# A change to a kernel

A Trainium2 kernel in Tile for eight cores. Each change is traced through the code before it is run; then its result is given, and at the end why.

## The inputs

From the reference program:

~~~python
kernel_name = 'mk_xattn_ffn_d1_seqx_r8_8ed88a'
~~~

The reference program's inputs, by name, type and shape, before any split over the cores:

~~~text
x: bfloat16 [8, 56, 128]
ctx_1024: bfloat16 [8, 1500, 128]
L0_xattn_Wq: bfloat16 [128, 1024]
L0_xattn_Wkv: bfloat16 [128, 2048]
L0_xattn_Wo: bfloat16 [1024, 128]
L0_xattn_g_in: bfloat16 [128]
L0_xattn_g_out: bfloat16 [128]
L0_xattn_null_kv: bfloat16 [2, 64]
L0_ffn_w_gate: bfloat16 [512, 128]
L0_ffn_w_up: bfloat16 [512, 128]
L0_ffn_w_down: bfloat16 [128, 512]
~~~

## The kernel

This version passes the check below. Lines that stand in the diff are not repeated here, as marked.

~~~python
# ... lines 1 to 307 stand in the diff
~~~

## The check

Each version is built for the chip and then run in the instruction-level simulator with its race detector on. The run must end, and the outputs must be finite and agree with the reference within bounds. A version can fail by a data race, a semaphore race, a deadlock, NaN or inf, wrong values, a read of memory that it has not written, or a refusal by the build. The simulator fills memory that was never written with NaN and refuses most reads of bytes that still belong to an earlier tile. Tile gives a tile its slot at its first write; tiles of one tag take their slots in the order in which the code first writes them, while other ready work may be reordered; a deadlock over slots is found when the kernel is built.

## Change 1, to the kernel above

~~~diff
--- before.py
+++ after.py
@@ -1,307 +1,424 @@
-import numpy as np
-import ml_dtypes
 import concourse.bass as bass
 from concourse import mybir
+from concourse.masks import make_identity
 BF = mybir.dt.bfloat16
+F16 = mybir.dt.float16
 F32 = mybir.dt.float32
 ALU = mybir.AluOpType
 ACTF = mybir.ActivationFunctionType
 AX = mybir.AxisListType
-MAGIC = 12582912.0
+ET = mybir.EngineType
 N = 56
 R = 896
-SPLIT = 512
+CUT = 512
+ORDER = (1, 2, 3, 4, 5, 0)
+ROUND16 = 1536.0
+DMIN = 1e-5 * (1e-5 ** 0.5)
 def input_shard_spec():
     b = ("core_a", "core_b", "hbm")
     return {"x": (b, None, None), "ctx_1024": (b, None, None)}
-def _consts():
-    c = np.zeros((128, 1544), np.float32)
-    c[:, 0:128] = np.eye(128)
-    for g in range(7):
-        for p in range(128):
-            c[p, 128 + g * 56 + (g * 128 + p) % 56] = 1.0
-    for t in range(8):
-        for p in range(128):
-            c[p, 520 + t * 16 + 2 * t + p // 64] = 1.0
-    for r in range(896):
-        c[r // 56, 648 + r] = 1.0
-    return c.astype(ml_dtypes.bfloat16)
 def kernel(tc, ins, outs):
     nc = tc.nc
-    out = outs[0]
+    with tc.sbuf_pool(name="sb", bufs=1) as sb, tc.psum_pool(name="ps", bufs=1) as ps:
+        with tc.manual_schedule(engines={ET.PE, ET.DVE, ET.Activation, ET.Pool, ET.SP}):
+            _body(tc, nc, sb, ps, ins, outs[0])
+def _body(tc, nc, sb, ps, ins, out):
+    pe, dve, act, pool, sp = nc.tensor, nc.vector, nc.scalar, nc.gpsimd, nc.sync
     x, ctx = ins["x"], ins["ctx_1024"]
-    cst = nc.inline_tensor(_consts(), name="cst_tab")
-    with tc.sbuf_pool(name="sb", bufs=1) as sb, tc.psum_pool(name="ps", bufs=1) as ps:
-        def T(shape, dt, name):
-            return sb.tile(shape, dt, name=name)
-        xs = T([N, 128], BF, "xs")
-        nc.sync.dma_start(out=xs[:], in_=x[0, :, :])
-        consts = T([128, 1544], BF, "consts")
-        nc.scalar.dma_start(out=consts[:], in_=cst[:, :])
-        ident = consts[:, 0:128]
-        wk = T([128, 1024], BF, "wk")
-        nc.sync.dma_start(out=wk[:], in_=ins["L0_xattn_Wkv"][:, 0:1024])
-        ctxs = T([128, 12, 128], BF, "ctxs")
-        nc.scalar.dma_start(out=ctxs[0:125], in_=ctx[0].rearrange("(p t) d -> p t d", t=12))
-        wq = T([128, 1024], BF, "wq")
-        nc.sync.dma_start(out=wq[:], in_=ins["L0_xattn_Wq"][:, :])
-        nk2 = T([128, 2], BF, "nk2")
-        gin = T([128, 1], BF, "gin")
-        with nc.allow_non_contiguous_dma(reason="small"):
-            nc.gpsimd.dma_start(out=gin[:], in_=ins["L0_xattn_g_in"].rearrange("(p o) -> p o", o=1))
-            nc.gpsimd.dma_start(out=nk2[0:64], in_=ins["L0_xattn_null_kv"].rearrange("j p -> p j"))
-            nc.gpsimd.dma_start(out=nk2[64:128], in_=ins["L0_xattn_null_kv"].rearrange("j p -> p j"))
-        wv = T([128, 1024], BF, "wv")
-        nc.sync.dma_start(out=wv[:], in_=ins["L0_xattn_Wkv"][:, 1024:2048])
-        wo = T([128, 8, 128], BF, "wo")
-        nc.scalar.dma_start(out=wo[:], in_=ins["L0_xattn_Wo"].rearrange("(t p) d -> p t d", p=128))
-        wf = T([128, 3, 512], BF, "wf")
-        nc.sync.dma_start(out=wf[:, 0, :], in_=ins["L0_ffn_w_gate"].rearrange("(p j) d -> p (j d)", j=4))
-        nc.scalar.dma_start(out=wf[:, 1, :], in_=ins["L0_ffn_w_up"].rearrange("(p j) d -> p (j d)", j=4))
-        nc.sync.dma_start(out=wf[:, 2, :], in_=ins["L0_ffn_w_down"][:, :])
-        gout = T([N, 128], BF, "gout")
-        nc.scalar.dma_start(out=gout[:], in_=ins["L0_xattn_g_out"][None, :].broadcast_to([N, 128]))
-        mhalf = T([128, 1], F32, "mhalf")
-        nc.gpsimd.memset(mhalf[:], -0.5)
-        onesf = T([128, 128], F32, "onesf")
-        nc.gpsimd.memset(onesf[:], 1.0)
-        def rsqrt(dst, src):
-            nc.gpsimd.tensor_tensor(dst, src, mhalf[0:N], op=ALU.pow)
-        def stats(src, nm):
-            st = T([N, 6], F32, nm + "st")
-            nc.vector.bn_stats(st[:], src)
-            mv = T([N, 2], F32, nm + "mv")
-            nc.vector.bn_aggr(mv[:], st[:])
-            return mv
-        mx = T([N, 1], F32, "mx")
-        nc.vector.reduce_max(mx[:], xs[:], axis=AX.X)
-        mv = stats(xs[:], "l1")
-        dd = T([N, 1], F32, "dd")
-        nc.vector.tensor_tensor(dd[:], mx[:], mv[:, 0:1], op=ALU.subtract)
-        nc.vector.tensor_scalar(dd[:], dd[:], dd[:], 1e-5, op0=ALU.mult, op1=ALU.mult)
-        nc.vector.tensor_tensor(dd[:], dd[:], mv[:, 1:2], op=ALU.add)
-        rs1 = T([N, 1], F32, "rs1")
-        rsqrt(rs1[:], dd[:])
-        yb = T([N, 128], BF, "yb")
-        nc.vector.tensor_scalar(yb[:], xs[:], mv[:, 0:1], rs1[:], op0=ALU.subtract, op1=ALU.mult)
-        psS = [ps.tile([128, 2, 512], F32, name=f"psS{i}") for i in range(2)]
-        psA = [ps.tile([128, 512], F32, name=f"psA{i}") for i in range(3)]
-        psM = ps.tile([128, 512], F32, name="psM")
-        def bank_bf(t):
-            return t.bitcast(BF)
-        wkT = T([128, 8, 128], BF, "wkT")
-        tb = psA[0][:].bitcast(BF)
-        for t in range(8):
-            nc.tensor.transpose(tb[:, t * 128:(t + 1) * 128], wk[:, t * 128:(t + 1) * 128], ident)
-        nc.vector.tensor_copy(wkT[:].rearrange("p t d -> p (t d)"), tb[:, 0:1024])
-        ctxT = T([128, 12, 128], BF, "ctxT")
-        nc.gpsimd.memset(ctxT[:, :, 125:128], 0.0)
-        ctxa = T([128, 12, 130], BF, "ctxa")
-        nc.gpsimd.memset(ctxa[:, :, 128:129], 1.0)
-        nc.gpsimd.memset(ctxa[96:128, 0, 0:128], 0.0)
-        nc.vector.tensor_copy(ctxa[:, 0, 129:130], ident[:, 125:126])
-        nc.vector.tensor_copy(ctxa[0:125, :, 0:128], ctxs[0:125])
-        for hlf, bank in ((0, psA[1]), (1, psA[2])):
-            tb = bank[:].bitcast(BF)
-            for t in range(6):
-                nc.tensor.transpose(tb[:, t * 128:t * 128 + 125], ctxs[0:125, hlf * 6 + t, :], ident[0:125, 0:125])
-            nc.vector.tensor_copy(ctxT[:, hlf * 6:hlf * 6 + 6, 0:125],
-                                  tb[:, 0:768].rearrange("p (t k) -> p t k", k=128)[:, :, 0:125])
-        tb = psM[:].bitcast(BF)
-        nc.tensor.transpose(tb[:, 0:N], yb[:], ident[0:N, 0:N])
-        ginf = T([128, 1], F32, "ginf")
-        nc.vector.tensor_copy(ginf[:], gin[:])
-        yT = T([128, N], BF, "yT")
-        nc.vector.tensor_scalar(yT[:], tb[:, 0:N], ginf[:], None, op0=ALU.mult)
-        qps = psS[0]
-        for t in range(8):
-            nc.tensor.matmul(qps[:, 0, t * 56:(t + 1) * 56], lhsT=wq[:, t * 128:(t + 1) * 128], rhs=yT[:],
-                             start=True, stop=True)
-        qbd = T([128, 8, 2, 56], BF, "qbd")
-        nc.gpsimd.memset(qbd[0:64, :, 1, :], 0.0)
-        nc.gpsimd.memset(qbd[64:128, :, 0, :], 0.0)
-        qv = qps[:, 0, 0:448].rearrange("p (t n) -> p t n", n=56)
-        nc.vector.tensor_copy(qbd[0:64, :, 0, :], qv[0:64])
-        nc.scalar.copy(qbd[64:128, :, 1, :], qv[64:128])
-        qflat = qbd[:].rearrange("p t j n -> p (t j n)")
-        k0c = T([128, 128], BF, "k0c")
-        nc.gpsimd.memset(k0c[:], 0.0)
-        nc.vector.tensor_copy(k0c[:, 125:126], nk2[:, 0:1])
-        qp = T([128, R], BF, "qp")
-        qpp = psS[1]
-        for t in range(8):
-            nc.tensor.matmul(qpp[:, t // 4, (t % 4) * 112:(t % 4 + 1) * 112], lhsT=wkT[:, t, :],
-                             rhs=qflat[:, t * 112:(t + 1) * 112], start=True, stop=True)
-        nc.vector.tensor_copy(qp[:, 0:448], qpp[:, 0, 0:448])
-        nc.scalar.copy(qp[:, 448:896], qpp[:, 1, 0:448])
-        sums = T([128, 3], F32, "sums")
-        junk = T([128, 512], BF, "junk")
+    Wq, Wkv, Wo = ins["L0_xattn_Wq"], ins["L0_xattn_Wkv"], ins["L0_xattn_Wo"]
+    nkv = ins["L0_xattn_null_kv"]
+    def T(shape, dt, name):
+        return sb.tile(shape, dt, name=name)
+    xs = T([N, 128], BF, "xs")
+    gB = T([N, 128], BF, "gB")
+    goB = T([N, 128], BF, "goB")
+    wq = T([128, 1024], BF, "wq")
+    wk = T([128, 1024], BF, "wk")
+    wv = T([128, 1024], BF, "wv")
+    wo = T([128, 8, 128], BF, "wo")
+    ctxs = T([128, 12, 128], BF, "ctxs")
+    wf = T([128, 3, 512], BF, "wf")
+    cview = ctx[0].rearrange("(p t) d -> p t d", t=12)
+    H1 = 640
+    sp.dma_start(out=xs[:], in_=x[0, :, :])
+    act.dma_start(out=gB[:], in_=ins["L0_xattn_g_in"][None, :].broadcast_to([N, 128]))
+    sp.dma_start(out=wq[:, 0:H1], in_=Wq[:, 0:H1])
+    act.dma_start(out=wk[:, 0:H1], in_=Wkv[:, 0:H1])
+    sp.dma_start(out=ctxs[0:125, 0:6, :], in_=cview[:, 0:6, :])
+    act.dma_start(out=ctxs[0:125, 6:12, :], in_=cview[:, 6:12, :])
+    sp.dma_start(out=wq[:, H1:1024], in_=Wq[:, H1:1024])
+    act.dma_start(out=wk[:, H1:1024], in_=Wkv[:, H1:1024])
+    act.preload_act_table(ACTF.Exp)
+    sp.dma_start(out=wv[:], in_=Wkv[:, 1024:2048])
+    sp.dma_start(out=wo[:], in_=Wo.rearrange("(t p) d -> p t d", p=128))
+    sp.dma_start(out=wf[:, 0, :], in_=ins["L0_ffn_w_gate"].rearrange("(p j) d -> p (j d)", j=4))
+    sp.dma_start(out=wf[:, 1, :], in_=ins["L0_ffn_w_up"].rearrange("(p j) d -> p (j d)", j=4))
+    sp.dma_start(out=wf[:, 2, :], in_=ins["L0_ffn_w_down"][:, :])
+    sp.dma_start(out=goB[:], in_=ins["L0_xattn_g_out"][None, :].broadcast_to([N, 128]))
+    warm = T([128, 512], BF, "warm")
+    dve.memset(warm[:], 0.0)
+    ident = T([128, 128], BF, "ident")
+    make_identity(nc, ident[:])
+    k0c = T([128, 128], BF, "k0c")
+    pool.memset(k0c[:], 0.0)
+    nvB = T([128, 128], BF, "nvB")
+    with nc.allow_non_contiguous_dma(reason="64 element column"):
+        pool.dma_start(out=k0c[0:64, 125:126], in_=nkv[0, :].rearrange("(p o) -> p o", o=1))
+        pool.dma_start(out=k0c[64:128, 125:126], in_=nkv[0, :].rearrange("(p o) -> p o", o=1))
+    for j in range(2):
+        pool.dma_start(out=nvB[:, j * 64:(j + 1) * 64], in_=nkv[1:2, :].broadcast_to([128, 64]))
+    mhalf = T([128, 1], F32, "mhalf")
+    pool.memset(mhalf[:], -0.5)
+    onesf = T([128, 128], F32, "onesf")
+    pool.memset(onesf[:], 1.0)
+    qbd = T([128, 8, 2, 56], BF, "qbd")
+    pool.memset(qbd[0:64, :, 1, :], 0.0)
+    pool.memset(qbd[64:128, :, 0, :], 0.0)
+    ctxT = T([128, 12, 128], BF, "ctxT")
+    pool.memset(ctxT[:, :, 125:128], 0.0)
+    ctxa = T([128, 12, 130], BF, "ctxa")
+    pool.memset(ctxa[:, :, 128:130], 1.0)
+    pool.memset(ctxa[96:128, 0, 0:128], 0.0)
+    hT = T([128, 64], BF, "hT")
+    pool.memset(hT[:], 0.0)
+    sc = T([128, 8], F32, "sc")
+    pool.memset(sc[:], 1.0)
+    OT = T([128, 8 * 56 + 72], BF, "OT")
+    pool.memset(OT[:, 448:520], 0.0)
+    ident16 = T([128, 128], F16, "ident16")
+    psS = [ps.tile([128, 2, 512], F32, name=f"psS{i}") for i in range(2)]
+    psA = [ps.tile([128, 512], F32, name=f"psA{i}") for i in range(3)]
+    psM = ps.tile([128, 512], F32, name="psM")
+    bM, bA = psM[:].bitcast(BF), [a[:].bitcast(BF) for a in psA]
+    def warmup(n, w=512):
+        for _ in range(n):
+            pe.matmul(psS[1][:, 1, 0:w], lhsT=warm[:, 0:128], rhs=warm[:, 0:w], start=True, stop=True)
+    def stats(src, nm):
+        st = T([N, 6], F32, nm + "st")
+        dve.bn_stats(st[:], src)
+        return st
+    def aggr(st, nm):
+        mv = T([N, 2], F32, nm + "mv")
+        dve.bn_aggr(mv[:], st[:])
+        return mv
+    warmup(5)
+    st1 = stats(xs[:], "l1")
+    mx = T([N, 1], F32, "mx")
+    dve.reduce_max(mx[:], xs[:], axis=AX.X)
+    mv1 = aggr(st1, "l1")
+    xg = T([N, 128], BF, "xg")
+    dve.scalar_tensor_tensor(xg[:], xs[:], mv1[:, 0:1], gB[:], op0=ALU.subtract, op1=ALU.mult)
+    dd = T([N, 1], F32, "dd")
+    dve.tensor_tensor(dd[:], mx[:], mv1[:, 0:1], op=ALU.subtract)
+    pe.transpose(bM[:, 0:N], xg[:], ident[0:N, 0:N])
+    xT = T([128, N], BF, "xT")
+    act.copy(xT[:], bM[:, 0:N])
+    e1 = T([N, 1], F32, "e1")
+    dve.tensor_scalar(e1[:], dd[:], dd[:], 1e-5, op0=ALU.mult, op1=ALU.mult)
+    v1 = T([N, 1], F32, "v1")
+    dve.tensor_tensor(v1[:], e1[:], mv1[:, 1:2], op=ALU.add)
+    rs1 = T([N, 1], F32, "rs1")
+    pool.tensor_tensor(rs1[:], v1[:], mhalf[0:N], op=ALU.pow)
+    def q_mm(t, bank):
+        pe.matmul(bank, lhsT=wq[:, t * 128:(t + 1) * 128], rhs=xT[:], start=True, stop=True)
+    for t in range(5):
+        q_mm(t, psS[0][:, 0, t * 56:(t + 1) * 56])
+    qv = psS[0][:, 0, 0:280].rearrange("p (t n) -> p t n", n=56)
+    act.copy(qbd[0:64, 0:5, 0, :], qv[0:64])
+    act.copy(qbd[64:128, 0:5, 1, :], qv[64:128])
+    wkT = T([128, 8, 128], BF, "wkT")
+    for t in range(5):
+        pe.transpose(bA[0][:, t * 128:(t + 1) * 128], wk[:, t * 128:(t + 1) * 128], ident[:])
+    dve.tensor_copy(wkT[:, 0:5, :].rearrange("p t d -> p (t d)"), bA[0][:, 0:640])
+    diag = T([N, N], F32, "diag")
+    dve.tensor_scalar(diag[:], ident[0:N, 0:N], rs1[:], None, op0=ALU.mult)
+    pe.matmul(psM[:, 128:128 + N], lhsT=onesf[0:N, :], rhs=diag[:], start=True, stop=True)
+    rsB = T([128, N], F32, "rsB")
+    dve.tensor_copy(rsB[:], psM[:, 128:128 + N])
+    for t in range(6):
+        pe.transpose(bA[1][:, t * 128:t * 128 + 125], ctxs[0:125, t, :], ident[0:125, 0:125])
+    act.copy(ctxT[:, 0:6, 0:125], bA[1][:, 0:768].rearrange("p (t k) -> p t k", k=128)[:, :, 0:125])
+    qflat = qbd[:].rearrange("p t j n -> p (t j n)")
+    def qp_mm(t, dst, a=0, b=112):
+        pe.matmul(dst, lhsT=wkT[:, t, :], rhs=qflat[:, t * 112 + a:t * 112 + b], start=True, stop=True)
+    qp = T([128, R], BF, "qp")
+    def qp_evac(c0, c1, src):
+        c = c0
+        while c < c1:
+            e = min(c1, (c // 56 + 1) * 56) if c % 56 else c + ((c1 - c) // 56) * 56
+            if e == c:
+                e = c1
+            o = c % 56
+            w = e - c
+            if w > 56:
+                dve.tensor_tensor(qp[:, c:e].rearrange("p (h n) -> p h n", n=56),
+                                  src[:, c - c0:e - c0].rearrange("p (h n) -> p h n", n=56),
+                                  rsB[:].unsqueeze(1).broadcast_to([128, w // 56, 56]), op=ALU.mult)
+            else:
+                dve.tensor_tensor(qp[:, c:e], src[:, c - c0:e - c0], rsB[:, o:o + w], op=ALU.mult)
+            c = e
+    for t in range(4):
+        qp_mm(t, psS[1][:, 0, t * 112:(t + 1) * 112])
+    qp_mm(4, psS[1][:, 0, 448:512], 0, 64)
+    qp_evac(0, CUT, psS[1][:, 0, :])
+    for t in range(6):
+        pe.transpose(bA[2][:, t * 128:t * 128 + 125], ctxs[0:125, 6 + t, :], ident[0:125, 0:125])
+    dve.tensor_copy(ctxT[:, 6:12, 0:125], bA[2][:, 0:768].rearrange("p (t k) -> p t k", k=128)[:, :, 0:125])
+    dve.tensor_copy(ctxa[:, 0, 129:130], ident[:, 125:126])
+    dve.tensor_copy(ctxa[0:125, 0:6, 0:128], ctxs[0:125, 0:6, :])
+    dve.tensor_copy(ctxa[0:125, 6:12, 0:128], ctxs[0:125, 6:12, :])
+    P = T([128, 12, R], BF, "P")
+    qs = T([128, R], BF, "qs")
+    lrec = T([128, 7], F32, "lrec")
+    p0n = T([128, 7], F32, "p0n")
+    an = T([128, 7, 128], BF, "an")
+    nvp = T([128, 7, 128], BF, "nvp")
+    atT = T([128, R], BF, "atT")
+    def acc(g):
+        if g < 3:
+            return psA[0][:, g * 130:(g + 1) * 130]
+        if g == 3:
+            return psA[1][:, 0:130]
+        return psA[2][:, (g - 4) * 130:(g - 3) * 130]
+    steps = [(0, tp) for tp in ORDER] + [(1, tp) for tp in ORDER]
+    rng = ((0, CUT, (0, 1, 2, 3)), (CUT, R, (4, 5, 6)))
+    def scores(i):
+        part, tp = steps[i]
+        c0, c1, _ = rng[part]
+        S = psS[i % 2]
+        for k in range(2):
+            t = 2 * tp + k
+            pe.matmul(S[:, k, 0:c1 - c0], lhsT=ctxT[:, t, :], rhs=qp[:, c0:c1], start=True, stop=(t > 0))
+            if t == 0:
+                pe.matmul(S[:, k, 0:c1 - c0], lhsT=k0c[:], rhs=qs[:, c0:c1], start=False, stop=True)
+        act.activation(P[:, 2 * tp:2 * tp + 2, c0:c1], S[:, :, 0:c1 - c0], ACTF.Exp, scale=0.125)
+    def attend(i):
+        part, tp = steps[i]
+        _, _, gs = rng[part]
+        for k in range(2):
+            t = 2 * tp + k
+            kk = 126 if t == 0 else 125
+            cc = 130 if t == 0 else 129
+            for g in gs:
+                first = (tp == ORDER[0] and k == 0 and g in (0, 3, 4))
+                pe.matmul(acc(g)[:, 0:cc], lhsT=P[0:kk, t, g * 128:(g + 1) * 128], rhs=ctxa[0:kk, t, 0:cc],
+                          start=first, stop=(tp == ORDER[-1] and k == 1), skip_group_check=True)
+    def normalise(gs, engs):
+        g0, n = gs[0], len(gs)
+        a = acc(g0)
+        if n > 1:
+            bank = psA[0] if g0 == 0 else psA[2]
+            v = bank[:, 0:n * 130].rearrange("p (g c) -> p g c", c=130)
+            dve.reciprocal(lrec[:, g0:g0 + n], v[:, :, 128])
+        else:
+            dve.reciprocal(lrec[:, g0:g0 + 1], a[:, 128:129])
+        for g, e in zip(gs, engs):
+            if e is dve:
+                dve.tensor_scalar(an[:, g, :], acc(g)[:, 0:128], lrec[:, g:g + 1], None, op0=ALU.mult)
+            else:
+                act.activation(an[:, g, :], acc(g)[:, 0:128], ACTF.Copy, scale=lrec[:, g:g + 1])
+        for g in gs:
+            dve.tensor_scalar(p0n[:, g:g + 1], acc(g)[:, 129:130], lrec[:, g:g + 1], None, op0=ALU.mult)
+    def nulls(gs):
+        for g in gs:
+            dve.tensor_scalar(nvp[:, g, :], nvB[:], p0n[:, g:g + 1], None, op0=ALU.mult)
+    def flip(gs, engs):
+        for i, g in enumerate(gs):
+            pe.transpose(bM[:, i * 128:(i + 1) * 128], an[:, g, :], ident[:])
+        w = len(gs) * 128
+        c0 = gs[0] * 128
+        if len(engs) == 1:
+            dve.tensor_copy(atT[:, c0:c0 + w], bM[:, 0:w])
+        else:
+            h = w * 2 // 3 // 2 * 2
+            dve.tensor_copy(atT[:, c0:c0 + h], bM[:, 0:h])
+            act.copy(atT[:, c0 + h:c0 + w], bM[:, h:w])
+    def heads(half, bank):
+        base = half * 448
+        for t in range(half * 4, half * 4 + 4):
+            c = t * 112
+            pe.matmul(bank[:, c - base:c - base + 112], lhsT=wv[:, t * 128:(t + 1) * 128], rhs=atT[:, c:c + 112],
+                      start=(t == half * 4), stop=False, skip_group_check=True)
+        for g in range(7):
+            a, b = max(g * 128, base), min((g + 1) * 128, base + 448)
+            if a < b:
+                pe.matmul(bank[:, a - base:b - base], lhsT=nvp[:, g, :], rhs=ident[:, a - g * 128:b - g * 128],
+                          start=False, stop=True, skip_group_check=True)
+        ov = bank[:, 0:448].rearrange("p (t j n) -> p t j n", j=2, n=56)
+        dst = OT[:, half * 224:half * 224 + 224].rearrange("p (t n) -> p t n", n=56)
+        dve.tensor_copy(dst[0:64], ov[0:64, :, 0, :])
+        (dve.tensor_copy if half == 0 else act.copy)(dst[64:128], ov[64:128, :, 1, :])
+    o128 = psA[0][:, 0:128]
+    def project(half):
+        for t in range(half * 4, half * 4 + 4):
+            pe.matmul(o128, lhsT=OT[:, t * 56:t * 56 + 128], rhs=wo[:, t, :], start=(t == 0), stop=(t == 7))
+    sums = T([128, 3], F32, "sums")
+    junk = T([128, 512], BF, "junk")
+    wmean = T([128, 3], F32, "wmean")
+    thr = T([128, 6], F32, "thr")
+    wt = T([128, 3, 512], BF, "wt")
+    wtT = T([128, 3, 512], BF, "wtT")
+    def ffn_mean():
         for m in range(3):
-            nc.vector.tensor_reduce(sums[:, m:m + 1], wf[:, m, :], axis=AX.X, op=ALU.add, apply_absolute_value=True)
-        tot = psA[2]
-        nc.tensor.matmul(tot[:, 256:259], lhsT=onesf[:], rhs=sums[:], start=True, stop=True)
-        wmean = T([128, 3], F32, "wmean")
-        nc.vector.tensor_scalar(wmean[:], tot[:, 256:259], 1.0 / 65536.0, 1e-5, op0=ALU.mult, op1=ALU.max)
-        thr = T([128, 6], F32, "thr")
-        nc.vector.tensor_scalar(thr[:, 0:3], wmean[:], 0.5, None, op0=ALU.mult)
-        nc.vector.tensor_scalar(thr[:, 3:6], wmean[:], -0.5, None, op0=ALU.mult)
-        wt = T([128, 3, 512], BF, "wt")
-        for m in range(3):
-            nc.vector.tensor_scalar(junk[:], wf[:, m, :], thr[:, 3 + m:4 + m], None, op0=ALU.is_lt)
-            nc.vector.scalar_tensor_tensor(wt[:, m, :], wf[:, m, :], thr[:, m:m + 1], junk[:], op0=ALU.is_gt,
-                                           op1=ALU.subtract)
-        wtT = T([128, 3, 512], BF, "wtT")
-        def ffn_transposes(m):
-            tb = psM[:].bitcast(BF)
-            for j in range(4):
-                src = wt[:, m, j * 128:(j + 1) * 128] if m < 2 else \
-                    wt[:, 2, :].rearrange("p (q j) -> p j q", j=4)[:, j, :]
-                nc.tensor.transpose(tb[:, j * 128:(j + 1) * 128], src, ident)
-            nc.vector.tensor_copy(wtT[:, m, :], tb[:, 0:512])
-        wvT = T([128, 8, 128], BF, "wvT")
-        tb = psM[:].bitcast(BF)
-        for t in range(8):
-            nc.tensor.transpose(tb[:, t * 128:(t + 1) * 128], wv[:, t * 128:(t + 1) * 128], ident)
-        nc.vector.tensor_copy(wvT[:].rearrange("p t d -> p (t d)"), tb[:, 0:1024])
-        wp = T([128, 2, 8, 128], BF, "wp")
-        for q2 in range(2):
-            for par, bank in ((0, psM), (1, psA[2])):
-                for i in range(4):
-                    t = q2 * 4 + i
-                    nc.tensor.matmul(bank[:, i * 128:(i + 1) * 128], lhsT=wvT[par * 64:par * 64 + 64, t, :],
-                                     rhs=wo[par * 64:par * 64 + 64, t, :], start=True, stop=True)
-                nc.vector.tensor_copy(wp[:, par, q2 * 4:q2 * 4 + 4, :].rearrange("p h d -> p (h d)"), bank[:])
-        nvf = T([128, 1], F32, "nvf")
-        nc.vector.tensor_copy(nvf[:], nk2[:, 1:2])
-        nvb = T([128, 8, 16], BF, "nvb")
-        nc.vector.tensor_scalar(nvb[:].rearrange("p t c -> p (t c)"), consts[:, 520:648], nvf[:], None, op0=ALU.mult)
-        for t in range(8):
-            nc.tensor.matmul(psM[0:16, 0:128], lhsT=nvb[:, t, :], rhs=wo[:, t, :], start=(t == 0), stop=(t == 7))
-        nvw = T([16, 128], BF, "nvw")
-        nc.vector.tensor_copy(nvw[:], psM[0:16, 0:128])
-        nvg = T([128, 7, 128], BF, "nvg")
-        for c, (a, b) in enumerate(((0, 4), (4, 7))):
-            for g in range(a, b):
-                nc.tensor.matmul(psM[:, (g - a) * 128:(g - a + 1) * 128], lhsT=consts[0:16, 648 + g * 128:648 + (g + 1) * 128],
-                                 rhs=nvw[:], start=True, stop=True)
-            nc.vector.tensor_copy(nvg[:, a:b, :].rearrange("p g d -> p (g d)"), psM[:, 0:(b - a) * 128])
-        for m in range(3):
-            ffn_transposes(m)
-        P = T([128, 12, R], BF, "P")
-        atT = T([128, R], BF, "atT")
-        lrec = T([128, 7], F32, "lrec")
-        an = T([128, 7, 128], BF, "an")
-        ep = T([128, 7, 56], BF, "ep")
-        def acc(g):
-            if g < 3:
-                return psA[0][:, g * 130:(g + 1) * 130]
-            if g == 3:
-                return psA[1][:, 0:130]
-            return psA[2][:, (g - 4) * 130:(g - 3) * 130]
-        for part, (c0, c1, gs) in enumerate(((0, 512, (0, 1, 2, 3)), (512, 896, (4, 5, 6)))):
-            w = c1 - c0
-            for tp in range(6):
-                S = psS[tp % 2]
-                for k in range(2):
-                    t = 2 * tp + k
-                    nc.tensor.matmul(S[:, k, 0:w], lhsT=ctxT[:, t, :], rhs=qp[:, c0:c1], start=True, stop=(t > 0))
-                    if t == 0:
-                        nc.tensor.matmul(S[:, k, 0:w], lhsT=k0c[:], rhs=qflat[:, c0:c1], start=False, stop=True)
-                nc.scalar.activation(P[:, 2 * tp:2 * tp + 2, c0:c1], S[:, :, 0:w], ACTF.Exp, scale=0.125)
-                for k in range(2):
-                    t = 2 * tp + k
-                    kk = 126 if t == 0 else 125
-                    for g in gs:
-                        first = (t == 0 and g in (0, 3, 4))
-                        a = acc(g)
-                        nc.tensor.matmul(a if t == 0 else a[:, 0:129], lhsT=P[0:kk, t, g * 128:(g + 1) * 128],
-                                         rhs=ctxa[0:kk, t, 0:(130 if t == 0 else 129)],
-                                         start=first, stop=(t == 11), skip_group_check=True)
-            for g in gs:
-                a = acc(g)
-                nc.vector.reciprocal(lrec[:, g:g + 1], a[:, 128:129])
-                nc.vector.tensor_scalar(an[:, g, :], a[:, 0:128], lrec[:, g:g + 1], None, op0=ALU.mult)
-                nc.vector.tensor_scalar(ep[:, g, :], consts[:, 128 + g * 56:128 + (g + 1) * 56], a[:, 129:130],
-                                        lrec[:, g:g + 1], op0=ALU.mult, op1=ALU.mult)
-            tb = psM[:].bitcast(BF)
-            for g in gs:
-                nc.tensor.transpose(tb[:, (g - gs[0]) * 128:(g - gs[0] + 1) * 128], an[:, g, :], ident)
-            nc.vector.tensor_copy(atT[:, c0:c1], tb[:, 0:w])
-        o = psA[1][0:N, 256:384]
-        for h in range(16):
-            nc.tensor.matmul(o, lhsT=atT[:, h * 56:(h + 1) * 56], rhs=wp[:, h % 2, h // 2, :], start=(h == 0), stop=False)
-        for g in range(7):
-            nc.tensor.matmul(o, lhsT=ep[:, g, :], rhs=nvg[:, g, :], start=False, stop=(g == 6))
-        om = T([N, 1], F32, "om")
-        nc.vector.reduce_max(om[:], o, axis=AX.X)
-        mv2 = stats(o, "l2")
-        e2 = T([N, 1], F32, "e2")
-        nc.vector.tensor_scalar(e2[:], om[:], om[:], 1e-5, op0=ALU.mult, op1=ALU.mult)
-        nc.vector.tensor_tensor(e2[:], e2[:], mv2[:, 1:2], op=ALU.add)
-        rs2 = T([N, 1], F32, "rs2")
-        rsqrt(rs2[:], e2[:])
-        sg = T([N, 1], F32, "sg")
-        nc.vector.tensor_scalar(sg[:], om[:], 0.0, -2.0, op0=ALU.is_lt, op1=ALU.mult)
-        nc.vector.tensor_scalar(sg[:], sg[:], 1.0, rs2[:], op0=ALU.add, op1=ALU.mult)
-        z = T([N, 128], F32, "z")
-        nc.vector.tensor_scalar(z[:], o, mv2[:, 0:1], sg[:], op0=ALU.subtract, op1=ALU.mult)
-        nc.vector.tensor_tensor(z[:], z[:], gout[:], op=ALU.mult)
-        nc.vector.tensor_tensor(z[:], z[:], xs[:], op=ALU.add)
-        mv3 = stats(z[:], "l3")
-        rs3 = T([N, 1], F32, "rs3")
-        v3 = T([N, 1], F32, "v3")
-        nc.vector.tensor_scalar(v3[:], mv3[:, 1:2], 1e-5, None, op0=ALU.add)
-        rsqrt(rs3[:], v3[:])
-        hn = T([N, 128], F32, "hn")
-        nc.vector.tensor_scalar(hn[:], z[:], mv3[:, 0:1], rs3[:], op0=ALU.subtract, op1=ALU.mult)
-        am = T([N, 1], F32, "am")
-        nc.vector.tensor_reduce(am[:], hn[:], axis=AX.X, op=ALU.max, apply_absolute_value=True)
-        nc.vector.tensor_scalar(am[:], am[:], 1e-5, 1.0 / 127.0, op0=ALU.max, op1=ALU.mult)
-        ia = T([N, 1], F32, "ia")
-        nc.vector.reciprocal(ia[:], am[:])
-        nc.vector.tensor_scalar(hn[:], hn[:], ia[:], MAGIC, op0=ALU.mult, op1=ALU.add)
-        hq = T([N, 128], BF, "hq")
-        nc.vector.tensor_scalar(hq[:], hn[:], -MAGIC, 127.0, op0=ALU.add, op1=ALU.min)
-        tb = psM[:].bitcast(BF)
-        nc.tensor.transpose(tb[:, 0:N], hq[:], ident[0:N, 0:N])
-        hT = T([128, N], BF, "hT")
-        nc.vector.tensor_copy(hT[:], tb[:, 0:N])
-        G = psS[0][0:N, 0, :]
-        U = psS[0][0:N, 1, :]
-        nc.tensor.matmul(G, lhsT=hT[:], rhs=wtT[:, 0, :], start=True, stop=True)
-        nc.tensor.matmul(U, lhsT=hT[:], rhs=wtT[:, 1, :], start=True, stop=True)
-        cg = T([N, 1], F32, "cg")
-        nc.vector.tensor_scalar(cg[:], am[:], wmean[0:N, 0:1], 0.5, op0=ALU.mult, op1=ALU.mult)
-        cu = T([N, 1], F32, "cu")
-        nc.vector.tensor_scalar(cu[:], am[:], wmean[0:N, 1:2], cg[:], op0=ALU.mult, op1=ALU.mult)
-        th = T([N, 512], F32, "th")
-        nc.scalar.activation(th[:], G, ACTF.Tanh, scale=cg[:])
-        nc.vector.scalar_tensor_tensor(th[:], th[:], 1.0, G, op0=ALU.add, op1=ALU.mult)
-        pr = T([N, 512], F32, "pr")
-        nc.vector.scalar_tensor_tensor(pr[:], th[:], cu[:], U, op0=ALU.mult, op1=ALU.mult)
-        am2 = T([N, 1], F32, "am2")
-        nc.vector.tensor_reduce(am2[:], pr[:], axis=AX.X, op=ALU.max, apply_absolute_value=True)
-        nc.vector.tensor_scalar(am2[:], am2[:], 1e-5, 1.0 / 127.0, op0=ALU.max, op1=ALU.mult)
-        ia2 = T([N, 1], F32, "ia2")
-        nc.vector.reciprocal(ia2[:], am2[:])
-        nc.vector.tensor_scalar(pr[:], pr[:], ia2[:], MAGIC, op0=ALU.mult, op1=ALU.add)
-        pq = T([N, 512], BF, "pq")
-        nc.vector.tensor_scalar(pq[:], pr[:], -MAGIC, 127.0, op0=ALU.add, op1=ALU.min)
-        tb = psM[:].bitcast(BF)
+            dve.tensor_reduce(sums[:, m:m + 1], wf[:, m, :], axis=AX.X, op=ALU.add, apply_absolute_value=True)
+        pe.matmul(psM[:, 300:303], lhsT=onesf[:], rhs=sums[:], start=True, stop=True)
+        dve.tensor_scalar(wmean[:], psM[:, 300:303], 1.0 / 65536.0, 1e-5, op0=ALU.mult, op1=ALU.max)
+        dve.tensor_scalar(thr[:, 0:3], wmean[:], 0.5, None, op0=ALU.mult)
+        dve.tensor_scalar(thr[:, 3:6], wmean[:], -0.5, None, op0=ALU.mult)
+    def ffn_tern(m):
+        dve.tensor_scalar(junk[:], wf[:, m, :], thr[:, 3 + m:4 + m], None, op0=ALU.is_lt)
+        dve.scalar_tensor_tensor(wt[:, m, :], wf[:, m, :], thr[:, m:m + 1], junk[:], op0=ALU.is_gt, op1=ALU.subtract)
+    def ffn_flip(m, bank, eng):
         for j in range(4):
-            nc.tensor.transpose(tb[:, j * 56:(j + 1) * 56], pq[:, j * 128:(j + 1) * 128], ident[0:N, 0:N])
-        pT = T([128, 4, N], BF, "pT")
-        nc.vector.tensor_copy(pT[:].rearrange("p j n -> p (j n)"), tb[:, 0:224])
-        D = psA[0][0:N, 0:128]
-        for j in range(4):
-            nc.tensor.matmul(D, lhsT=pT[:, j, :], rhs=wtT[:, 2, j * 128:(j + 1) * 128], start=(j == 0), stop=(j == 3))
-        cd = T([N, 1], F32, "cd")
-        nc.vector.tensor_scalar(cd[:], am2[:], wmean[0:N, 2:3], None, op0=ALU.mult)
-        yo = T([N, 128], BF, "yo")
-        nc.vector.scalar_tensor_tensor(yo[:], D, cd[:], z[:], op0=ALU.mult, op1=ALU.add)
-        every = T([N, 8, 128], BF, "every")
-        with tc.collective(replica_groups=[list(range(8))], shared_outs=[every[:]], sems=1) as cc:
-            (recv,) = cc.sems
-            inc = cc.remote_dma_broadcast_einops(every[:], yo[:], remote_sem=recv, repeat="R p f -> S p R f")
-            cc.wait_inc(recv, 16, acquire=[every[:]])
-        nc.sync.dma_start(out=out.rearrange("b t d -> t b d"), in_=every[:])
+            src = wt[:, m, j * 128:(j + 1) * 128] if m < 2 else wt[:, 2, :].rearrange("p (q j) -> p j q", j=4)[:, j, :]
+            pe.transpose(bank[:, j * 128:(j + 1) * 128], src, ident[:])
+        eng(wtT[:, m, :], bank[:, 0:512])
+    scores(0)
+    scores(1)
+    for t in range(5, 8):
+        q_mm(t, psM[:, 0:168][:, (t - 5) * 56:(t - 4) * 56])
+    qv2 = psM[:, 0:168].rearrange("p (t n) -> p t n", n=56)
+    dve.tensor_copy(qbd[0:64, 5:8, 0, :], qv2[0:64])
+    dve.tensor_copy(qbd[64:128, 5:8, 1, :], qv2[64:128])
+    for t in range(5, 8):
+        pe.transpose(bM[:, 512 + (t - 5) * 128:512 + (t - 4) * 128], wk[:, t * 128:(t + 1) * 128], ident[:])
+    dve.tensor_copy(wkT[:, 5:8, :].rearrange("p t d -> p (t d)"), bM[:, 512:896])
+    pool.tensor_tensor(qs[:].rearrange("p (h n) -> p h n", n=56), qbd[:].rearrange("p t j n -> p (t j) n"),
+                       rsB[:].unsqueeze(1).broadcast_to([128, 16, 56]), op=ALU.mult)
+    attend(0)
+    scores(2)
+    qp_mm(4, psA[2][:, 0:48], 64, 112)
+    for t in range(5, 8):
+        qp_mm(t, psA[2][:, 48 + (t - 5) * 112:48 + (t - 4) * 112])
+    qp_evac(CUT, R, psA[2][:, 0:384])
+    attend(1)
+    scores(3)
+    ffn_mean()
+    for i in range(2, 6):
+        attend(i)
+        scores(i + 2)
+        if i < 5:
+            ffn_tern(i - 2)
+    normalise((0, 1, 2), (dve, dve, dve))
+    normalise((3,), (dve,))
+    nulls((0, 1, 2, 3))
+    attend(6)
+    scores(8)
+    flip((0, 1, 2, 3), (dve,))
+    attend(7)
+    scores(9)
+    heads(0, psA[0])
+    attend(8)
+    scores(10)
+    project_half_ready = True
+    attend(9)
+    scores(11)
+    project(0)
+    attend(10)
+    attend(11)
+    normalise((4, 5, 6), (dve, act, dve))
+    flip((4, 5, 6), (dve, act))
+    nulls((4, 5, 6))
+    heads(1, psA[1])
+    project(1)
+    o = psA[0][0:N, 0:128]
+    dve.tensor_copy(ident16[:], ident[:])
+    om = T([N, 1], F32, "om")
+    dve.reduce_max(om[:], o, axis=AX.X)
+    st2 = stats(o, "l2")
+    ffn_flip(0, bA[2], act.copy)
+    ffn_flip(1, bM, act.copy)
+    e2 = T([N, 1], F32, "e2")
+    dve.tensor_scalar(e2[:], om[:], om[:], 1e-5, op0=ALU.mult, op1=ALU.mult)
+    mv2 = aggr(st2, "l2")
+    v2 = T([N, 1], F32, "v2")
+    dve.tensor_tensor(v2[:], e2[:], mv2[:, 1:2], op=ALU.add)
+    rs2 = T([N, 1], F32, "rs2")
+    pool.tensor_tensor(rs2[:], v2[:], mhalf[0:N], op=ALU.pow)
+    s2 = T([N, 1], F32, "s2")
+    dve.tensor_scalar(s2[:], om[:], 0.0, 2.0, op0=ALU.is_ge, op1=ALU.mult)
+    gs = T([N, 128], F32, "gs")
+    dve.scalar_tensor_tensor(gs[:], goB[:], s2[:], goB[:], op0=ALU.mult, op1=ALU.subtract)
+    og = T([N, 128], F32, "og")
+    ogs = T([N, 1], F32, "ogs")
+    dve.scalar_tensor_tensor(og[:], o, mv2[:, 0:1], gs[:], op0=ALU.subtract, op1=ALU.mult, accum_out=ogs[:])
+    ogm = T([N, 1], F32, "ogm")
+    dve.tensor_scalar(ogm[:], ogs[:], 1.0 / 128.0, None, op0=ALU.mult)
+    xc = T([N, 128], F32, "xc")
+    dve.tensor_scalar(xc[:], xs[:], mv1[:, 0:1], None, op0=ALU.subtract)
+    ogc = T([N, 128], F32, "ogc")
+    dve.tensor_scalar(ogc[:], og[:], ogm[:], None, op0=ALU.subtract)
+    zc = T([N, 128], F32, "zc")
+    dve.scalar_tensor_tensor(zc[:], ogc[:], rs2[:], xc[:], op0=ALU.mult, op1=ALU.add)
+    dmax = T([N, 1], F32, "dmax")
+    dve.tensor_reduce(dmax[:], zc[:], axis=AX.X, op=ALU.max, apply_absolute_value=True)
+    sq = T([N, 128], F32, "sq")
+    ss = T([N, 1], F32, "ss")
+    act.activation(sq[:], zc[:], ACTF.Square, accum_out=ss[:])
+    v3 = T([N, 1], F32, "v3")
+    pool.tensor_scalar(v3[:], ss[:], 1.0 / 128.0, 1e-5, op0=ALU.mult, op1=ALU.add)
+    rs3 = T([N, 1], F32, "rs3")
+    pool.tensor_tensor(rs3[:], v3[:], mhalf[0:N], op=ALU.pow)
+    am0 = T([N, 1], F32, "am0")
+    dve.tensor_scalar(am0[:], dmax[:], DMIN, 1.0 / 127.0, op0=ALU.max, op1=ALU.mult)
+    r1 = T([N, 1], F32, "r1")
+    dve.reciprocal(r1[:], am0[:])
+    hq = T([N, 128], F16, "hq")
+    dve.tensor_scalar(hq[:], zc[:], r1[:], ROUND16, op0=ALU.mult, op1=ALU.add)
+    h16 = psA[1][:].bitcast(F16)
+    pe.transpose(h16[:, 0:N], hq[:], ident16[0:N, 0:N])
+    dve.tensor_scalar(hT[:, 0:N], h16[:, 0:N], -ROUND16, 127.0, op0=ALU.add, op1=ALU.min)
+    GU = psS[0]
+    for hf in range(2):
+        pe.matmul(GU[hf * 64:hf * 64 + 64, 0, 0:256], lhsT=hT[:], rhs=wtT[:, 0, hf * 256:hf * 256 + 256],
+                  start=True, stop=True, skip_group_check=True)
+    for hf in range(2):
+        pe.matmul(GU[hf * 64:hf * 64 + 64, 1, 0:256], lhsT=hT[:], rhs=wtT[:, 1, hf * 256:hf * 256 + 256],
+                  start=True, stop=True, skip_group_check=True)
+    am = T([N, 1], F32, "am")
+    dve.tensor_tensor(am[:], am0[:], rs3[:], op=ALU.mult)
+    for hf in range(2):
+        dve.tensor_scalar(sc[hf * 64:hf * 64 + N, 0:1], am[:], wmean[0:N, 0:1], 0.5, op0=ALU.mult, op1=ALU.mult)
+    cu = T([N, 1], F32, "cu")
+    dve.tensor_tensor(cu[:], am[:], wmean[0:N, 1:2], op=ALU.mult)
+    for hf in range(2):
+        dve.tensor_tensor(sc[hf * 64:hf * 64 + N, 1:2], sc[0:N, 0:1], cu[:], op=ALU.mult)
+    z = T([N, 128], F32, "z")
+    dve.scalar_tensor_tensor(z[:], og[:], rs2[:], xs[:], op0=ALU.mult, op1=ALU.add)
+    th = T([128, 256], F32, "th")
+    act.activation(th[:], GU[:, 0, 0:256], ACTF.Tanh, scale=sc[:, 0:1])
+    ffn_flip(2, bA[2], act.copy)
+    Z = T([128, 256], F32, "Z")
+    dve.scalar_tensor_tensor(Z[:], th[:], 1.0, GU[:, 0, 0:256], op0=ALU.add, op1=ALU.mult)
+    pr = T([128, 256], F32, "pr")
+    dve.scalar_tensor_tensor(pr[:], Z[:], sc[:, 1:2], GU[:, 1, 0:256], op0=ALU.mult, op1=ALU.mult)
+    am2 = T([128, 1], F32, "am2")
+    dve.tensor_reduce(am2[:], pr[:], axis=AX.X, op=ALU.max, apply_absolute_value=True)
+    am3 = T([128, 1], F32, "am3")
+    for hf in range(2):
+        dve.tensor_tensor(am3[hf * 64:hf * 64 + 64], am2[0:64], am2[64:128], op=ALU.max)
+    dve.tensor_scalar(am3[:], am3[:], 1e-5, 1.0 / 127.0, op0=ALU.max, op1=ALU.mult)
+    r2 = T([128, 1], F32, "r2")
+    dve.reciprocal(r2[:], am3[:])
+    pq = T([128, 256], F16, "pq")
+    dve.tensor_scalar(pq[:], pr[:], r2[:], ROUND16, op0=ALU.mult, op1=ALU.add)
+    cd = T([N, 1], F32, "cd")
+    dve.tensor_tensor(cd[:], am3[0:N], wmean[0:N, 2:3], op=ALU.mult)
+    p16 = psM[:].bitcast(F16)
+    for j in range(2):
+        pe.transpose(p16[:, j * 128:(j + 1) * 128], pq[:, j * 128:(j + 1) * 128], ident16[:])
+    pT = T([128, 2, 128], BF, "pT")
+    dve.tensor_scalar(pT[:].rearrange("p j n -> p (j n)"), p16[:, 0:256], -ROUND16, 127.0, op0=ALU.add, op1=ALU.min)
+    D = psA[1][0:64, 256:384]
+    for k in range(4):
+        hf, j = k // 2, k % 2
+        pe.matmul(D, lhsT=pT[:, j, hf * 64:hf * 64 + 64], rhs=wtT[:, 2, k * 128:(k + 1) * 128],
+                  start=(k == 0), stop=(k == 3))
+    yo = T([N, 128], BF, "yo")
+    dve.scalar_tensor_tensor(yo[:], psA[1][0:N, 256:384], cd[:], z[:], op0=ALU.mult, op1=ALU.add)
+    every = T([N, 8, 128], BF, "every")
+    with tc.collective(replica_groups=[list(range(8))], shared_outs=[every[:]], sems=1) as cc:
+        (recv,) = cc.sems
+        cc.remote_dma_broadcast_einops(every[:], yo[:], remote_sem=recv, repeat="R p f -> S p R f")
+        cc.wait_inc(recv, 16, acquire=[every[:]])
+    sp.dma_start(out=out.rearrange("b t d -> t b d"), in_=every[:])
~~~

### Trace

1. Hunks in order.
 - Imports and constants: `make_identity`, `F16`, `CUT`, `ORDER`, `ROUND16` and `DMIN` arrive; the inline table goes.
 - Everything runs under `tc.manual_schedule` on five engines.
 - Loads are split at `H1 = 640`, and `gB`/`goB` are broadcast.
 - Zeroing on Pool covers `k0c`, `qbd`, `ctxT`, `ctxa`, `hT`, `sc` and `OT[:, 448:520]`.
 - The layer-one scale moves behind Q through `rsB`; `qs` feeds the null key.
 - Scores and attention are pipelined over 12 steps in `ORDER`.
 - Values go through `wv`, `heads` and `project` with `OT`; `wvT`, `wp` and `nvg` are gone.
 - The FFN rounds in F16 and uses 64-partition halves.
 - The tail broadcast and output DMA remain.

2. PSUM space. `psS` is two tiles of two banks, `psA` three banks and `psM` one: 4 + 3 + 1 = 8 banks of 2 KiB, which is the whole buffer. The largest SBUF tile is `P`, 12*896*2 = 21504 bytes per partition; the other tiles are far smaller. Every tile has its own name, so no slot is passed between tiles and no slot deadlock arises.

3. Are the `qp` columns all written? For `qp_evac(0, 512, ...)`, c = 0 gives e = 504 with width 504, then c = 504 gives e = 512 with width 8 and o = 0. For `qp_evac(512, 896, ...)`, c = 512 gives o = 8, e = 560 and width 48; then c = 560 gives e = 896. The second source is 48 columns from `qp_mm(4, ..., 64, 112)` plus 3*112, or 384. Q tiles 0 to 4 are copied before the first group, and tiles 5 to 7 before the second. The columns match.

4. Accumulation in `acc`. `first` holds at tp = 1, k = 0 for g in 0, 3, 4, each the first matmul in its bank. For g = 1, 2, 5, 6 the start is false, but the bank's bits were just cleared, so the first write overwrites. Column 129 is first written at t = 0, in the last trip, also onto a clear bit. This is the Trainium skill's PSUM idiom: `first_mm` only on the first matmul in that bank and quadrant, with disjoint columns. It holds.

5. The score pipeline. `scores(i)` uses `psS[i % 2]`. `scores(2)` overwrites `psS[0]` after step 0's Exp has read it, an ordinary dependency. tp = 0 is met at i = 5 and i = 11; `qs` is written before `attend(0)` and covers all 896 columns. `scores(6)` needs `qp[512:896]`, evacuated after `scores(2)`. For P, `kk` is 125 or 126, so `ctxa` row 125 matters only at t = 0, where `ctxa[96:128, 0, 0:128]` was zeroed and columns 128:130 were set.

6. `heads(0, psA[0])` reads `atT[:, 0:448]` after `flip((0, 1, 2, 3), ...)` filled 0:512. It adds `nvp` for g = 0..3, with g = 3 using `ident[:, 0:64]`. It then writes `dst = OT[:, half * 224:half * 224 + 224]`, that is `OT[:, 0:224]` on both partition halves. `heads(1, ...)` writes `OT[:, 224:448]`.

7. Does `project` read only written columns? It uses `lhsT=OT[:, t * 56:t * 56 + 128]`, 128 columns where only 56 belong to tile t. The emission order is `heads(0, psA[0])`, attend 8, scores 10, attend 9, scores 11, then `project(0)`; `heads(1, psA[1])` comes later, after `normalise((4, 5, 6), ...)`.
 - t = 0 reads 0:128, written.
 - t = 1 reads 56:184, written.
 - t = 2 reads 112:240; 224:240 has no writer yet.
 - t = 3 reads 168:296; 224:296 has no writer yet.

 The only zeroing is `pool.memset(OT[:, 448:520], 0.0)`, which serves t = 6 and t = 7 (336:464, 392:520). So 224:296 is read before any write.

8. Could another order rescue it? The `heads(1)` writes are traced after the read, so the dependency is write-after-read and they must wait for `project(0)`. PE also takes its matmuls in program order under the manual schedule. The unwritten read is therefore certain on every run.

9. What does it spoil? Stationary columns 56 to 127 feed output partitions 56 to 127 of `o128 = psA[0][:, 0:128]`, whereas the later read is `o = psA[0][0:N, 0:128]`. The numbers used for the output stay clean. The fault is the read itself.

10. FFN tail. `hT` columns 56:64 are zeroed, so the 64-column stationary is fully written. `GU` halves go to different quadrants, so each start clears only its own bits. F16 at 1536 has unit spacing, so adding `ROUND16` rounds to an integer; `h16` and `p16` match their input dtype in the transposes. `sc` rows 56:64 and 120:128 hold 1.0. No further unwritten read appears here.

11. Operands of `dve.tensor_tensor(am3[...], am2[0:64], am2[64:128], op=ALU.max)`. Two SBUF tensors start at partitions 0 and 64. The Trainium skill's Vector page says the vendor back end refuses a `tensor_tensor` whose SBUF inputs start on different partitions, and that such an instruction can hang with a later one. Tile handles the hang by making the later instructions wait, which suggests the builder accepts the form. Whether this build invokes that back-end check is not shown. It stays a possible refusal.

12. Other operands. No Vector instruction takes two PSUM tensors: `Z`, `pr`, `og` and `yo` take one each. Pool touches only SBUF. `D` starts at column 256 of `psA[1]` after `h16` was consumed. The collective tail keeps `recv` with a count of 16 and one wait.

13. Weighing. The certain fault is `project(0)` at t = 2, reading `OT[:, 224:240]` before `heads(1)` writes it; it should be met in simulation as a read of unwritten memory, possibly reported as NaN on the way. The `am3` quadrant mismatch could be refused earlier by the build, but less surely. Passing would require the simulator to tolerate the read of unwritten bytes. The forecast is a read of memory never written.

Verdict before the run: it reads memory that it has not written, or goes out of bounds (chance of passing: 17 in 100).

### Result

The version read memory that it had not written, or went out of bounds.

~~~text
concourse.bass_interp.WorkerFailure: Worker process crashed during simulation: 1 (exit code 1), 2 (exit code 1), 3 (exit code 1), 4 (exit code 1), 5 (exit code 1), 6 (exit code 1), 7 (exit code 1), 8 (exit code 1)
Worker 1 raised RuntimeError: Attempt to read data for sbuf tensor OT_156 (id: 26) accessed memory that's partially uninitialized
(The other workers' errors are in this exception's `raised`, and on stderr.)
~~~

## Trying a fix

Step 7 found this fault. The sbuf tensor `OT_156` in the message is `OT`, and its partially uninitialized bytes are columns 224:296, met first at t = 2 of `project(0)` as 224:240. Zeroing must also reach these columns; widening the memset keeps `project(0)` early.

~~~diff
--- before.py
+++ after.py
@@ -85,5 +85,5 @@
     pool.memset(sc[:], 1.0)
     OT = T([128, 8 * 56 + 72], BF, "OT")
-    pool.memset(OT[:, 448:520], 0.0)
+    pool.memset(OT[:, 224:520], 0.0)
     ident16 = T([128, 128], F16, "ident16")
     psS = [ps.tile([128, 2, 512], F32, name=f"psS{i}") for i in range(2)]
~~~

With `OT[:, 224:520]` zeroed, `project(0)` reads only written columns, and the zeros reach only rows 56:128 of `o128`, which `o` leaves out. `heads(1)` rewrites 224:448 afterwards, ordered by Tile behind the memset and the early reads. No space is added. The build accepted the quadrant mismatch of `am3`. What remains is a hidden fault in the long FFN tail, the rounding against the bounds, or the collective. Chance of passing: 85 in 100.

The patched version passed the check.

The run confirms that the read at `project(0)` was the only fault the check met; the patched version was not run on a chip. The patch cures the fault for the check, and `project(0)` stays ahead of `heads(1, psA[1])`. It gives up a little independence: columns 224:448 now have two writers, so the copies of `heads(1, psA[1])` also follow the memset. Two other mends are open by the code, neither of them run: `project` could take only the 56 columns of its tile and write only partitions 0 to 55, or `project(0)` could be issued after `heads(1, psA[1])`.

## Why change 1 failed

The deciding rule is the check's stated refusal of unwritten memory. Before the change there was no `OT`: the projection took `atT[:, h * 56:(h + 1) * 56]`, exactly the 56 columns of one head. On a chip the output would not be harmed (not run). The Trainium skill's tensor-engine page gives a matmul as `lhsT.T @ rhs`, so a stationary column feeds only its own output partition, and no later line reads partitions 56 to 127 of `o128`.

On a chip. Only the checker objects to this; by the code and the pages no harm to the result on a chip follows (not run).

The trace in hindsight. The forecast was right. Step 7 decided it by listing the four 128-column reads against the written columns; steps 8 and 9 rightly ordered the read before `heads(1, psA[1])` and kept it out of `o`. Step 1 is false where "Zeroing on Pool covers" lists `sc`: the code has `pool.memset(sc[:], 1.0)`, as step 10 itself says. Step 11's doubt about the `am3` maximum, with inputs at partitions 0 and 64, rested on whether this build applies the back-end check. The patched version keeps that line, so this check accepts it, and the pass settles nothing about a chip.

To carry over. When a matmul's stationary slice is wider than the columns its tile owns and the producer is split into halves, check that the overhang of the first half's last slices is already written when they are issued, not only the padding at the end of the buffer.
